# A change to a kernel

A Trainium2 kernel in raw Bass. Each change is traced through the code before it is run; then its result is given, and at the end why.

## The inputs

The reference program's inputs, by name, type and shape:

~~~text
x: float32 [2, 512, 512]
ctx_512: float32 [2, 1024, 128]
g_xattn: float32 [1]
g_ffn: float32 [1]
L0_xattn_Wq: float32 [2048, 512]
L0_xattn_w_kc_q: float32 [16, 128, 384]
L0_xattn_w_kc_kv: float32 [16, 128, 128]
L0_xattn_W_qr: float32 [16, 384, 64]
L0_xattn_W_kr: float32 [16, 128, 64]
L0_xattn_Wo: float32 [512, 2048]
L0_ffn_w1: float32 [2048, 512]
L0_ffn_g1: float32 [512]
L0_ffn_w2: float32 [2048, 512]
L0_ffn_g2: float32 [512]
L0_ffn_w3: float32 [512, 2048]
L0_ffn_g3: float32 [2048]
~~~

## The kernel

This version passes the check below. Parts that the changes do not touch are left out, as marked.

~~~python
from contextlib import ExitStack
import numpy as np
import concourse.bass as bass
from concourse import mybir
ALU = mybir.AluOpType
ACT = mybir.ActivationFunctionType
F32 = mybir.dt.float32
F32R = mybir.dt.float32r
BF16 = mybir.dt.bfloat16
FP8 = mybir.dt.float8e4
I32 = mybir.dt.int32
AX_X = mybir.AxisListType.X
P = 128
BATCH, SEQ, DIM = 2, 512, 512
LCTX, DC = 1024, 128
HEADS, HK, DCQ, R = 16, 128, 384, 64
FF = 2048
TOK = BATCH * SEQ
TT = TOK // P
ST = SEQ // P
LT = LCTX // P
DT = DIM // P
QT = DCQ // P
PAIRS = HEADS // 2
UNITS = 2 * HEADS
NF = 512
WPARTS = 4
WHALF = FF // 2
LN_EPS = 1e-05
RMS_EPS = 1e-08
QMAX = 127.0
MAGIC = 1.5 * 2.0 ** 23
ATANH_HALF = 0.5493061443340549
SCORE_STEP = {0: 0, 1: 1, 3: 2, 4: 3}
EXP_STEP = {s + 1: t for s, t in SCORE_STEP.items()}
INV_STEP = {s + 2: t for s, t in SCORE_STEP.items()}
PV_STEP = [[(1, 6)], [(1, 7)], [], [(0, 0), (0, 1)], [(0, 2)], [(0, 3)], [(0, 4)], [(0, 5)]]
ET_RING = 4
CTX_STEP = 2
WEIGHT_STEPS = {0: (2, 5), 1: (4,), 2: (2, 7), 3: (6,)}
WEIGHT_STEPS_LAST = {0: (2, 5, 7), 1: (4,), 2: (2, 4)}
SIDE = [
    {0: ("k", 2, 0), 1: ("k", 2, 1), 2: ("q", 1), 4: ("out", 1, 0), 5: ("out", 1, 1), 6: ("out", 1, 2), 7: ("out", 1, 3)},
    {1: ("m",), 2: ("k", 3, 0), 3: ("a",), 5: ("k", 3, 1), 6: ("b", 0), 7: ("b", 1)},
    {0: ("k", 0, 0), 1: ("k", 0, 1), 2: ("q", 0), 3: ("out", 0, 0), 5: ("out", 0, 1), 6: ("out", 0, 2), 7: ("out", 0, 3)},
    {2: ("k", 1, 0), 5: ("k", 1, 1)},
]
SIDE_LAST_2 = {3: ("out", 0, 0), 4: ("out", 0, 1), 5: ("out", 0, 2), 6: ("out", 0, 3)}
def side_tasks(w, first, last):
    def wanted(task):
        before = task[:2] == ("out", 1)
        behind = task[0] in ("m", "a") or task == ("q", 0) or task[0] == "k" and task[1] < 2
        return not (first and before or last and behind)
    side = SIDE_LAST_2 if last and w == 2 else SIDE[w]
    return {c: task for c, task in side.items() if wanted(task)}
PROLOGUE_TASKS = [("m",), ("a",), ("q", 0), ("k", 0, 0), ("k", 0, 1), ("k", 1, 0), ("k", 1, 1)]
def orders(first, last):
    seq = [t for w in range(4) for _, t in sorted(side_tasks(w, first, last).items())]
    skip = ST if first else 0
    return {t: i + skip for i, t in enumerate(seq)}
ORDER = {"first": orders(True, False), "mid": orders(False, False), "last": orders(False, True)}
SIDE_PER_PAIR = len(ORDER["mid"])
SIDE_BASE = len(PROLOGUE_TASKS) - ST
HI_KINDS = ("q", "k", "b")
HI_ORDER = {v: {t: i for i, t in enumerate([t for t in o if t[0] in HI_KINDS])} for v, o in ORDER.items()}
HI_PER_PAIR = len(HI_ORDER["mid"])
HI_BASE = sum(t[0] in HI_KINDS for t in PROLOGUE_TASKS)
def side_index(p, variant, task):
    return SIDE_PER_PAIR * p + (SIDE_BASE + ORDER[variant][task])
def hi_index(p, variant, task):
    return HI_PER_PAIR * p + (HI_BASE + HI_ORDER[variant][task])
def bank(w, c, side):
    return (w + 2 * c + side) % 3
def sides_until(p, variant, w, c):
    if c < 0:
        w, c = w - 1, c + LT
    order = ORDER[variant]
    first = min(order.values())
    count = sum(s <= c or v < w for v in range(w + 1) for s in side_tasks(v, variant == "first", variant == "last"))
    return SIDE_PER_PAIR * p + (SIDE_BASE + first + count)
KVT_BANK = (2, 0, 0, 1)
PRO_BANK = (0, 1, 1, 2, 0, 1, 2)
def build(nc, A):
    with ExitStack() as ctx:
        def sb(name, shape, dt=F32):
            return ctx.enter_context(nc.sbuf_tensor(name, shape, dt))
        def pst(name, shape, dt=F32):
            return ctx.enter_context(nc.psum_tensor(name, shape, dt))
        def sem(name):
            return ctx.enter_context(nc.semaphore(name))
# ... lines 91 to 94 left out
        E = sb("E", [P, 2, ST, LCTX])
# ... lines 96 to 119 left out
        def sa(name, shape, dt=F32):
            return att.enter_context(nc.sbuf_tensor(name, shape, dt))
# ... lines 122 to 125 left out
        kv_lo = sa("kv_lo", [P, BATCH, LT, DC], F32R)
        et_hi = sa("et_hi", [P, ET_RING, NF], F32R)
        et_lo = sa("et_lo", [P, ET_RING, NF], F32R)
        k_hi = sa("k_hi", [P, 2, LCTX], F32R)
        k_lo = sa("k_lo", [P, 2, LCTX], F32R)
        q_st = sa("q_st", [P, BATCH, 2, SEQ], F32R)
        ctx_hi = sa("ctx_hi", [P, 2, SEQ], F32R)
        ctx_lo = sa("ctx_lo", [P, 2, SEQ], F32R)
        a_sb = sa("a_sb", [P, DT, P])
        mz = sa("mz", [P, 2, P])
        b_hi = sa("b_hi", [P, 2, DIM], F32R)
        b_lo = sa("b_lo", [P, 2, DIM], F32R)
        wk_hi = sa("wk_hi", [P, 2, 2, R], F32R)
        wk_lo = sa("wk_lo", [P, 2, 2, R], F32R)
        wq_s = sa("wq_s", [P, 2, DIM])
        wkcq_s = sa("wkcq_s", [P, 2, QT, HK])
        wqr_s = sa("wqr_s", [P, 2, QT, R])
        wkv_s = sa("wkv_s", [P, 2, DC])
        wkr_s = sa("wkr_s", [P, 2, R])
# ... lines 145 to 176 left out
        ps_s = pst("ps_s", [P, 2, LCTX])
# ... lines 178 to 193 left out
        ln_var, ln_bias, rope_pool, kvlo_ready = (sem(n) for n in ("ln_var", "ln_bias", "rope_pool", "kvlo_ready"))
        kvhi_ready, kvt_psum, kvthi_ready, kvt_ready = (
            sem(n) for n in ("kvhi_ready", "kvt_psum", "kvthi_ready", "kvt_ready"))
        gate_ready, mz_zeroed = sem("gate_ready"), sem("mz_zeroed")
        side_done, side_hi, side_freed = sem("side_done"), sem("side_hi"), sem("side_freed")
        wkhi_ready, wk_ready = sem("wkhi_ready"), sem("wk_ready")
        scores_done, max_done, exp_done, inv_done, scaled = (
            sem(n) for n in ("scores_done", "max_done", "exp_done", "inv_done", "scaled"))
        et_done, ethi_done, et_split, pv_done, ctxhi_done, ctx_done = (
            sem(n) for n in ("et_done", "ethi_done", "et_split", "pv_done", "ctxhi_done", "ctx_done"))
        pool_passed, pe_passed = sem("pool_passed"), sem("pe_passed")
# ... lines 205 to 211 left out
        LAST_SIDE = SIDE_PER_PAIR * 7 + SIDE_BASE + len(ORDER["last"])
        def rope_parts(eng, b):
# ... lines 214 to 219 left out
            return (lambda: eng.tensor_tensor(pairs(rot, 0, half), pairs(kv_raw, half, DC), table(1, 0, half), ALU.mult),
                    lambda: eng.tensor_tensor(pairs(rot, half, DC), pairs(kv_raw, 0, half), table(1, half, DC), ALU.mult),
                    lambda: eng.tensor_tensor(pairs(kv_raw, 0, DC), pairs(kv_raw, 0, DC), table(0, 0, DC), ALU.mult),
                    lambda: eng.tensor_tensor(kv_raw[:, b, :, :], kv_raw[:, b, :, :], rot[:, b, :, :], ALU.add))
        def is0(p):
            return isinstance(p, int) and p == 0
        def next_unit(p, w):
            return (p, w + 1) if w < 3 else (p + 1, 0)
        def keys_index(p, variant, w):
            nw = (w + 1) % 4
            if nw == 1:
                if is0(p):
                    return len(PROLOGUE_TASKS) - 1
                return SIDE_PER_PAIR * p + (SIDE_BASE - SIDE_PER_PAIR + ORDER["mid"][("k", 1, 1)])
            return side_index(p, variant, ("k", 3, 1) if nw == 3 else ("q", nw // 2))
        y_ready, yg_ready, yam_ready, yms_ready, yms_scaled, yrms_ready, yfac_chain, q12_ready, ydeq_ready = (
            sem(n) for n in ("y_ready", "yg_ready", "yam_ready", "yms_ready", "yms_scaled", "yrms_ready",
                             "yfac_chain", "q12_ready", "ydeq_ready"))
# ... lines 238 to 247 left out
        HC = FF // NF
        HCH = 4
        T3_AT = (1, 2)
        def turn_at(t):
            return 3 if isinstance(t, int) and t == 0 else 0
# ... lines 253 to 279 left out
        def ffn_pool(pool):
            def ln2_root(i):
                cols = LN2_GROUPS[i]
                pool.wait_ge(ln2_var, i + 1)
                nc.gpsimd.tensor_tensor(ln2_rstd[:, cols], ln2_eps[:, cols], minus_half[:, cols], ALU.pow).then_inc(ln2_done, 1)
            def inv_root(ms, scaled_sem, ready_sem, n, out, t):
                pool.sem_inc(pool_passed, 1)
                nc.gpsimd.tensor_scalar(ms, ms, 1.0 / n, RMS_EPS, ALU.mult, ALU.add).then_inc(scaled_sem, 1)
                pool.wait_ge(scaled_sem, t + 1)
                nc.gpsimd.tensor_tensor(out, ms, minus_half[:, 0:1], ALU.pow).then_inc(ready_sem, 1)
            def normed(t, k):
                if not (isinstance(t, int) and t < 0):
                    pool.wait_ge(q12_ready, t + 1)
                pool.wait_ge(y_ready, t + 3)
                for i in range(2):
                    nc.gpsimd.tensor_tensor(yg[:, k, i, :], y_f[:, k, :], g12[:, i, :], ALU.mult).then_inc(yg_ready, 1)
                pool.wait_ge(yms_ready, t + 3)
                inv_root(y_ms[:, k:k + 1], yms_scaled, yrms_ready, DIM, y_rms[:, k:k + 1], t + 2)
            def step(t, k, mm=False, norm=False, turn=False, quant=False, out=False):
                if norm:
                    normed(t, k)
                for c in range(HC if mm else 0):
                    if mm:
                        cols = slice(c * NF, (c + 1) * NF)
                        if c == 0 and not (isinstance(t, int) and t < 2):
                            pool.wait_ge(q3_ready, t - 1)
                        pool.wait_ge(h_done, 4 * t + (c + 1))
                        nc.gpsimd.tensor_tensor(hg[:, k, cols], h_f[:, k, cols], g3[:, cols], ALU.mult).then_inc(hg_done, 1)
                if mm:
                    pool.wait_ge(hms_ready, t + 1)
                    inv_root(h_ms[:, k:k + 1], hms_scaled, hrms_ready, FF, h_rms[:, k:k + 1], t)
                if isinstance(t, int) and t == 0:
                    ln2_root(2)
            ln2_root(0)
            ln2_root(1)
            pool.wait_ge(ld_g, 48)
            normed(-2, 0)
            normed(-1, 1)
            ffn_steps(step, pool.Fori)
# ... lines 319 to 436 left out
                dve.wait_ge(side_freed, side_index(7, "last", ("out", 0, tiles[-1])) + 1)
# ... lines 438 to 602 left out
        def load_qw(sp, p):
            sp.dma_start(wkcq_s[:, :, :, :], A["wkcqT"][bass.ds(p, 1)].rearrange("o q h t k -> q (o h) t k")).then_inc(ld_qw, 16)
            sp.dma_start(wqr_s[:, :, :, :], A["wqr"][bass.ds(p, 1)].rearrange("o q h t r -> q (o h) t r")).then_inc(ld_qw, 16)
            sp.dma_start(wq_s[:, :, :], A["wq"][bass.ds(p, 1)].rearrange("o h k d -> k (o h) d")).then_inc(ld_qw, 16)
        def load_kr(sp, p):
            sp.dma_start(wkr_s[:, :, :], A["wkr"][bass.ds(p, 1)].rearrange("o h d r -> d (o h) r")).then_inc(ld_kr, 16)
        def sp_pair(sp, p, variant, part):
            if variant != "last":
                sp.wait_ge(side_done, 2 if is0(p) else SIDE_PER_PAIR * p + (SIDE_BASE - SIDE_PER_PAIR + ORDER["mid"][("a",)] + 1))
                load_qw(sp, p + 1)
                sp.wait_ge(wk_ready, 2 * p + 2)
                load_kr(sp, p + 1)
            if not is0(p):
                sp.wait_ge(side_done, SIDE_PER_PAIR * p + (SIDE_BASE - SIDE_PER_PAIR + ORDER["mid"][("b", 1)] + 1))
            sp.dma_start(wkv_s[:, :, :], A["wkv"][bass.ds(p, 1)].rearrange("o h k d -> k (o h) d")).then_inc(ld_bw, 16)
            sp.dma_start(wo_s[:, :, :], A["woT"][bass.ds(p, 1)].rearrange("o h k d -> k (o h) d")).then_inc(ld_bw, 16)
# ... lines 619 to 625 left out
        def _(sp):
            for b in range(BATCH):
                for t in (ST * b, ST * b + 2):
                    sp.dma_start(x_sb[:, t:t + 2, :], x_dram[:, t:t + 2, :]).then_inc(ld_x[b], 16)
                sp.dma_start(kv_raw[:, b, :, :], ctx_dram[:, b, :, :]).then_inc(ld_ctx[b], 16)
                if b == 0:
                    sp.dma_start(trig, trig_dram).then_inc(ld_ctx[0], 16)
            sp.wait_ge(kv_ready[0], 1)
            sp.wait_ge(kv_ready[1], 1)
            sp_pair(sp, 0, "first", 0)
            with sp.Fori(1, 4) as p:
                sp_pair(sp, p, "mid", p)
            with sp.Fori(4, 7) as p:
                sp_pair(sp, p, "mid", p - 4)
            sp_pair(sp, 7, "last", 3)
            ffn_sp(sp)
        def pool_unit(pool, p, w):
            for t in range(ST):
                e = E[:, w % 2, t, :]
                k = (w % 2) * ST + t
                pool.wait_ge(inv_done, 16 * p + (4 * w + t + 1))
                pool.sem_inc(pool_passed, 1)
                nc.gpsimd.tensor_scalar(e, e, rowinv[:, k:k + 1], 1.0, ALU.mult, ALU.mult).then_inc(scaled, 1)
        def pool_pair(pool, p, last=False):
            for w in range(4 - last):
                pool_unit(pool, *next_unit(p, w))
        @block.gpsimd
        def _(pool):
            pool.dma_start(g_raw[:, 0:1], A["g_x"].partition_broadcast(P)).then_inc(ld_gate, 16)
            pool.dma_start(g_raw[:, 1:2], A["g_f"].partition_broadcast(P)).then_inc(ld_gate, 16)
            for b in range(BATCH):
                cols = slice(ST * b, ST * b + ST)
                pool.wait_ge(ln_var, b + 1)
                nc.gpsimd.tensor_tensor(ln_rstd[:, cols], ln_eps[:, cols], minus_half[:, cols], ALU.pow).then_inc(pow_done, 1)
                if b == 0:
                    pool.wait_ge(ld_ctx[0], 32)
                    pool.wait_ge(ld_ctx[1], 16)
                    turn_a, turn_b, scale, add = rope_parts(nc.gpsimd, 1)
                    turn_a()
                    turn_b().then_inc(rope_pool, 1)
                    pool.wait_ge(rope_pool, 1)
                    scale().then_inc(rope_pool, 1)
                    pool.wait_ge(rope_pool, 2)
                    add().then_inc(kv_ready[1], 1)
            pool_unit(pool, 0, 0)
            pool_pair(pool, 0)
            with pool.Fori(1, 4) as p:
                pool_pair(pool, p)
            pool.wait_ge(w_taken, 24)
            nc.gpsimd.partition_all_reduce(w_tot, w_sum, P, bass.bass_isa.ReduceOp.add).then_inc(w_total, 1)
            with pool.Fori(4, 7) as p:
                pool_pair(pool, p)
            pool_pair(pool, 7, last=True)
            ffn_pool(pool)
        def side_matmuls(pe, p, variant, task, into, at=None):
            kind = task[0]
            q = p if at is not None else p + 1
            if kind == "m":
                pe.wait_ge(ld_qw, 48 * q + 48)
                if at is not None:
                    pe.wait_ge(mz_zeroed, 1)
                for h in range(2):
                    for t in range(QT):
                        rhs = wqr_s[:, h, t, :].rearrange("p (o r) -> p o r", o=1).broadcast_to([P, 2, R])
                        last = nc.tensor.matmul(into[:, h * P:(h + 1) * P].rearrange("p (o r) -> p o r", o=2),
                                                wkcq_s[:, h, t, :], rhs, start=(t == 0), stop=(t == QT - 1))
            elif kind == "a":
                pe.wait_ge(side_freed, 1 if at is not None else side_index(p, variant, ("m",)) + 1)
                for c in range(DT):
                    for h in range(2):
                        last = nc.tensor.matmul(into[:, c * P:(c + 1) * P], wq_s[:, h, c * P:(c + 1) * P],
                                                mz[:, h, :], start=(h == 0), stop=(h == 1))
            elif kind == "k":
                _, w, j = task
                b, h = divmod(w, 2)
                if at is not None:
                    pe.wait_ge(wk_ready, h + 1)
                    pe.wait_ge(kvt_ready, 2 * b + 2)
                elif w < 2:
                    pe.wait_ge(wk_ready, 2 * p + (2 + h + 1))
                cols = slice(j * NF, (j + 1) * NF)
                wh = wk_hi[:, h, :, :].rearrange("p a r -> p (a r)")
                wl = wk_lo[:, h, :, :].rearrange("p a r -> p (a r)")
                nc.tensor.matmul(into, wh, kvT_hi[:, b, cols], start=True, stop=False)
                nc.tensor.matmul(into, wl, kvT_hi[:, b, cols], start=False, stop=False)
                last = nc.tensor.matmul(into, wh, kvT_lo[:, b, cols], start=False, stop=True)
            elif kind == "q":
                b = task[1]
                if at is not None:
                    pe.wait_ge(side_freed, 2)
                    pe.wait_ge(xnt_copied, ST)
                for c in range(DT):
                    last = nc.tensor.matmul(into, a_sb[:, c, :], xnT[:, c, b * SEQ:(b + 1) * SEQ],
                                            start=(c == 0), stop=(c == DT - 1))
            elif kind == "b":
                h = task[1]
                pe.wait_ge(ld_bw, 32 * p + 32)
                last = nc.tensor.matmul(into, wkv_s[:, h, :], wo_s[:, h, :], start=True, stop=True)
            else:
                _, b, s = task
                pe.wait_ge(ctx_done, 4 * p + 2 if b == 0 else 4 * p)
                cols = slice(s * P, (s + 1) * P)
                for h in range(2):
                    nc.tensor.matmul(into, ctx_hi[:, h, cols], b_hi[:, h, :], start=(h == 0), stop=False)
                    nc.tensor.matmul(into, ctx_lo[:, h, cols], b_hi[:, h, :], start=False, stop=False)
                    last = nc.tensor.matmul(into, ctx_hi[:, h, cols], b_lo[:, h, :], start=False, stop=(h == 1))
            last.then_inc(side_done, 1)
        def score_matmuls(pe, p, w, t):
            if not (is0(p) and w == 0 and t < 2):
                pe.wait_ge(exp_done, 16 * p + (4 * w + t - 1))
            b, h = divmod(w, 2)
            lhsT = q_st[:, b, h, t * P:(t + 1) * P]
            for j in range(2):
                cols = slice(j * NF, (j + 1) * NF)
                nc.tensor.matmul(ps_s[:, t % 2, cols], lhsT, k_hi[:, w % 2, cols], start=True, stop=False)
                last = nc.tensor.matmul(ps_s[:, t % 2, cols], lhsT, k_lo[:, w % 2, cols], start=False, stop=True)
            last.then_inc(scores_done, 1)
        def pv_matmuls(pe, p, w, c):
            pe.wait_ge(et_split, 32 * p + (8 * w + c + 1))
            if c == 0 and not (is0(p) and w == 0):
                pe.wait_ge(ctx_done, 4 * p + w)
            b = w // 2
            nc.tensor.matmul(ps_ctx[:, :], kv_hi[:, b, c, :], et_hi[:, c % ET_RING, :], start=(c == 0), stop=False)
            nc.tensor.matmul(ps_ctx[:, :], kv_lo[:, b, c, :], et_hi[:, c % ET_RING, :], start=False, stop=False)
            nc.tensor.matmul(ps_ctx[:, :], kv_hi[:, b, c, :], et_lo[:, c % ET_RING, :], start=False, stop=(c == LT - 1))\
                .then_inc(pv_done, 1)
        def pe_pair(pe, p, variant):
            for w in range(4):
                tasks = side_tasks(w, variant == "first", variant == "last")
                for c in range(LT):
                    if c == 0:
                        pe.wait_ge(scaled, 16 * p + (4 * w + 4))
                    if is0(p) and w == 0 and c < 2:
                        pe.wait_ge(side_freed, len(PROLOGUE_TASKS))
                        pe.wait_ge(kvt_ready, 4)
                    else:
                        pe.wait_ge(side_freed, sides_until(p, variant, w, c - 2))
                    if not (is0(p) and w == 0 and c < 3):
                        pe.wait_ge(et_split, 32 * p + (8 * w + c - (1 if w == 0 and c < 2 else 2)))
                    into = ps_b[:, bank(w, c, 0), :]
                    for s in range(ST):
                        last = nc.tensor.transpose(into[:, s * P:(s + 1) * P],
                                                   E[:, w % 2, s, c * P:(c + 1) * P], ident[:, :])
                    last.then_inc(et_done, 1)
                    if c in tasks:
                        if not (is0(p) and w == 0 and c == 0):
                            pe.wait_ge(et_split, 32 * p + (8 * w + c))
                        if not (is0(p) and w == 0 and c < 3) and tasks[c] != ("a",):
                            pe.wait_ge(side_freed, sides_until(p, variant, w, c - 3))
                        side_matmuls(pe, p, variant, tasks[c], ps_b[:, bank(w, c, 1), :])
                    if c in SCORE_STEP and not (variant == "last" and w == 3):
                        if c == 0:
                            pe.wait_ge(side_freed, keys_index(p, variant, w) + 1)
                        score_matmuls(pe, *next_unit(p, w), SCORE_STEP[c])
                    for back, tile in PV_STEP[c]:
                        if not (variant == "first" and w < back):
                            pv_matmuls(pe, *((p, w - back) if w >= back else (p - 1, 3)), tile)
# ... lines 783 to 796 left out
        def _(pe):
            def task(i):
                side_matmuls(pe, 0, "first", PROLOGUE_TASKS[i], ps_b[:, PRO_BANK[i], :], at=i)
            def turn_kv(g):
                b, half = divmod(g, 2)
                pe.wait_ge(kv_ready[b], 1)
                if g == 1:
                    pe.wait_ge(side_freed, 1)
                for l in range(4):
                    last = nc.tensor.transpose(ps_b[:, KVT_BANK[g], l * P:(l + 1) * P], kv_raw[:, b, 4 * half + l, :], ident[:, :])
                last.then_inc(kvt_psum, 1)
            def turn_x(t, into):
                pe.wait_ge(xn_ready, t + 1)
                for c in range(DT):
                    last = nc.tensor.transpose(into[:, c * P:(c + 1) * P], xn[:, t // ST, t % ST, c * P:(c + 1) * P], ident[:, :])
                last.then_inc(xnt_psum, 1)
            pe.wait_ge(ld_const, 16)
            for t in range(ST):
                turn_x(t, ps_s4[:, t, :])
            task(0)
            task(1)
            turn_kv(0)
            turn_kv(1)
            task(2)
            for i in (3, 4):
                pe.wait_ge(kvt_ready, i - 2)
                task(i)
            pe.wait_ge(side_freed, 5)
            for t in range(ST):
                score_matmuls(pe, 0, 0, t)
                if t < 2:
                    pe.wait_ge(side_freed, 3 + t)
                    task(5 + t)
                if t == 2:
                    for g in (2, 3):
                        pe.wait_ge(side_freed, g + 3)
                        turn_kv(g)
            turn_x(ST, ps_ctx)
            pe.wait_ge(exp_done, 3)
            turn_x(ST + 1, ps_s4[:, 0, :])
            turn_x(ST + 2, ps_s4[:, 1, :])
            pe.wait_ge(xnt_copied, ST + 1)
            turn_x(ST + 3, ps_ctx)
            pe.wait_ge(xnt_copied, TT)
            pe_pair(pe, 0, "first")
            with pe.Fori(1, 4) as p:
                pe_pair(pe, p, "mid")
            with pe.Fori(4, 7) as p:
                pe_pair(pe, p, "mid")
            pe_pair(pe, 7, "last")
            for back, tile in PV_STEP[0] + PV_STEP[1]:
                pv_matmuls(pe, 7, 3, tile)
            ffn_pe(pe)
        def copy_act(out, in_):
            return nc.scalar.activation(out, in_, ACT.Copy)
        def side_high(act, p, variant, task, bank_in, at=None):
            idx = side_index(p, variant, task) if at is None else at
            act.wait_ge(side_done, idx + 1)
            kind = task[0]
            if kind == "k":
                _, w, j = task
                last = copy_act(k_hi[:, w % 2, j * NF:(j + 1) * NF], bank_in)
            elif kind == "q":
                b = task[1]
                copy_act(q_st[0:R, b, 0, :], bank_in[0:R, :])
                last = copy_act(q_st[R:2 * R, b, 1, :], bank_in[R:2 * R, :])
            else:
                last = copy_act(b_hi[:, task[1], :], bank_in)
            last.then_inc(side_hi, 1)
        def wk_high(act, h, ready):
            act.wait_ge(ld_kr, ready)
            copy_act(wk_hi[:, h, :, :], wkr_s[:, h, :].rearrange("p (o r) -> p o r", o=1).broadcast_to([P, 2, R]))\
                .then_inc(wkhi_ready, 1)
        def exp_tile(act, p, w, t):
            act.wait_ge(max_done, 16 * p + (4 * w + t + 1))
            k = (w % 2) * ST + t
            nc.scalar.activation(E[:, w % 2, t, :], ps_s[:, t % 2, :], ACT.Exp, bias=negmax[:, k:k + 1],
                                 accum_out=rowsum[:, k:k + 1]).then_inc(exp_done, 1)
        def ctx_high(act, p, w):
            act.wait_ge(pv_done, 32 * p + (8 * w + 8))
            copy_act(ctx_hi[:, w % 2, :], ps_ctx[:, :]).then_inc(ctxhi_done, 1)
        def sum_half(act, p, g, part):
            j, half = divmod(g, 2)
            if not (is0(p) and g == 0):
                act.wait_ge(w_taken, 6 * p + g)
            act.wait_ge(ld_w[half], 48 * p + 16 * (j + 1))
            at = part * 2 + (8 * j + half)
            nc.scalar.activation(w_neg[:, :], w_stage[:, half, :], ACT.Abs, accum_out=w_sum[:, bass.ds(at, 1)])\
                .then_inc(w_taken, 1)
        def act_pair(act, p, variant, mode, part):
            g = 0
            for w in range(4):
                tasks = side_tasks(w, variant == "first", variant == "last")
                for c in range(LT):
                    if c == CTX_STEP and w:
                        ctx_high(act, p, w - 1)
                    elif c == CTX_STEP and variant != "first":
                        ctx_high(act, p - 1, 3)
                    act.wait_ge(et_done, 32 * p + (8 * w + c + 1))
                    copy_act(et_hi[:, c % ET_RING, :], ps_b[:, bank(w, c, 0), :]).then_inc(ethi_done, 1)
                    late = c in tasks and tasks[c][0] == "q"
                    if c in tasks and tasks[c][0] in HI_KINDS and not late:
                        side_high(act, p, variant, tasks[c], ps_b[:, bank(w, c, 1), :])
                    if c in EXP_STEP and not (variant == "last" and w == 3):
                        exp_tile(act, *next_unit(p, w), EXP_STEP[c])
                    if late:
                        side_high(act, p, variant, tasks[c], ps_b[:, bank(w, c, 1), :])
                    if c == 5 and w in (1, 2) and variant != "last":
                        wk_high(act, w - 1, 16 * p + 32)
                    if c in WEIGHT_STEPS.get(w, ()) and mode == "sum":
                        sum_half(act, p, g, part)
                        g += 1
                    if variant == "last":
                        ffn_act_early(act, w, c)
        @block.scalar
        def _(act):
            act.dma_start(ident[:, :], A["ident"]).then_inc(ld_const, 16)
            load_qw(act, 0)
            load_kr(act, 0)
            act.wait_ge(ld_gate, 32)
            nc.scalar.activation(g_tanh, g_raw, ACT.Tanh).then_inc(gate_ready, 1)
            wk_high(act, 0, 16)
            wk_high(act, 1, 16)
            def task(i):
                side_high(act, 0, "first", PROLOGUE_TASKS[i], ps_b[:, PRO_BANK[i], :], at=i)
            def kvt_high(g):
                b, half = divmod(g, 2)
                act.wait_ge(kvt_psum, g + 1)
                copy_act(kvT_hi[:, b, half * NF:(half + 1) * NF], ps_b[:, KVT_BANK[g], :]).then_inc(kvthi_ready, 1)
            def kv_high(b):
                act.wait_ge(kv_ready[b], 1)
                copy_act(kv_hi[:, b, :, :], kv_raw[:, b, :, :]).then_inc(kvhi_ready, 1)
            def xnt_copy(t, bank_in):
                act.wait_ge(xnt_psum, t + 1)
                copy_act(xnT[:, :, t * P:(t + 1) * P], bank_in.rearrange("p (c s) -> p c s", c=DT)).then_inc(xnt_copied, 1)
# ... lines 932 to 938 left out
            for t in range(ST):
                if t == 0:
                    act.wait_ge(kvlo_ready, 1)
                exp_tile(act, 0, 0, t)
                if t < 2:
                    task(5 + t)
                if t in (1, 2):
                    act.wait_ge(ln_bias, 1)
                    for u in (ST, ST + 1) if t == 1 else (ST + 2, ST + 3):
# ... lines 948 to 951 left out
                    kvt_high(3)
            for t, bank_in in zip(range(ST, TT), (ps_ctx[:, :], ps_s4[:, 0, :], ps_s4[:, 1, :], ps_ctx[:, :])):
                xnt_copy(t, bank_in)
            kv_high(1)
            act_pair(act, 0, "first", "sum", 0)
            with act.Fori(1, 4) as p:
                act_pair(act, p, "mid", "sum", p)
# ... lines 959 to 963 left out
        def lo_part(out, full, hi):
            return nc.vector.tensor_tensor(out, full, hi.bitcast(F32), ALU.subtract)
        def side_low(dve, p, variant, task, bank_in, at=None, hi_at=None):
            kind = task[0]
            if kind in HI_KINDS:
                dve.wait_ge(side_hi, (hi_index(p, variant, task) if at is None else hi_at) + 1)
            else:
                dve.wait_ge(side_done, (side_index(p, variant, task) if at is None else at) + 1)
            if kind == "m":
                nc.vector.tensor_copy(mz[:, 0, 0:R], bank_in[:, 0:R])
                last = nc.vector.tensor_copy(mz[:, 1, R:P], bank_in[:, P:P + R])
            elif kind == "a":
                last = nc.vector.tensor_copy(a_sb[:, :, :].rearrange("p c r -> p (c r)"), bank_in)
            elif kind == "k":
                _, w, j = task
                cols = slice(j * NF, (j + 1) * NF)
                last = lo_part(k_lo[:, w % 2, cols], bank_in, k_hi[:, w % 2, cols])
            elif kind == "q":
                b = task[1]
                lo_part(q_st[R:P, b, 0, :], bank_in[0:R, :], q_st[0:R, b, 0, :])
                last = lo_part(q_st[0:R, b, 1, :], bank_in[R:P, :], q_st[R:P, b, 1, :])
            elif kind == "b":
                last = lo_part(b_lo[:, task[1], :], bank_in, b_hi[:, task[1], :])
            else:
                x = x_sb[:, ST * task[1] + task[2], :]
                last = nc.vector.scalar_tensor_tensor(x, bank_in, g_tanh[:, 0:1], x, ALU.mult, ALU.add)
            last.then_inc(side_freed, 1)
        def wk_low(dve, h, ready):
            dve.wait_ge(wkhi_ready, ready)
            nc.vector.tensor_tensor(wk_lo[:, h, :, :], wkr_s[:, h, :].rearrange("p (o r) -> p o r", o=1).broadcast_to([P, 2, R]),
                                    wk_hi[:, h, :, :].bitcast(F32), ALU.subtract).then_inc(wk_ready, 1)
        def max_tile(dve, p, w, t):
            dve.wait_ge(scores_done, 16 * p + (4 * w + t + 1))
            k = (w % 2) * ST + t
            nc.vector.tensor_reduce(negmax[:, k:k + 1], ps_s[:, t % 2, :], AX_X, ALU.max, negate=True).then_inc(max_done, 1)
        def inv_tile(dve, p, w, t):
            dve.wait_ge(exp_done, 16 * p + (4 * w + t + 1))
            k = (w % 2) * ST + t
            nc.vector.reciprocal(rowinv[:, k:k + 1], rowsum[:, k:k + 1]).then_inc(inv_done, 1)
# ... lines 1003 to 1012 left out
        def quant_end(dve, p, g, part):
            j, half = divmod(g, 2)
            nc.vector.scalar_tensor_tensor(w_tern[:, :], w_stage[:, half, :], w_thr[:, j:j + 1], w_neg[:, :],
                                           ALU.is_gt, ALU.subtract, saturate=False).then_inc(w_tern_ready, 1)
            dve.wait_ge(w_tern_ready, 6 * p + (g - 24 + 1))
            at = part * (FF // 4) + (j * WPARTS * FF // 4 + half * WHALF // 4)
            nc.vector.tensor_copy(wq8_words[:, bass.ds(at, WHALF // 4)], w_tern[:, :].bitcast(I32)).then_inc(w_taken, 1)
        def dve_pair(dve, p, variant, mode, part):
            g = 0
            for w in range(4):
                tasks = side_tasks(w, variant == "first", variant == "last")
                scores = not (variant == "last" and w == 3)
                for c in range(LT):
                    quant = c in (WEIGHT_STEPS_LAST if variant == "last" else WEIGHT_STEPS).get(w, ()) and mode == "quant"
                    if quant:
                        quant_start(dve, p, g)
                        dve.wait_ge(w_neg_ready, 6 * p + (g - 24 + 1))
                    if c == CTX_STEP and w:
                        ctx_low(dve, p, w - 1)
                    elif c == CTX_STEP and variant != "first":
                        ctx_low(dve, p - 1, 3)
                    dve.wait_ge(ethi_done, 32 * p + (8 * w + c + 1))
                    lo_part(et_lo[:, c % ET_RING, :], ps_b[:, bank(w, c, 0), :], et_hi[:, c % ET_RING, :]).then_inc(et_split, 1)
                    if c in INV_STEP and scores:
                        inv_tile(dve, *next_unit(p, w), INV_STEP[c])
                    late = c in tasks and tasks[c][0] == "q"
                    if c in tasks and not late:
                        side_low(dve, p, variant, tasks[c], ps_b[:, bank(w, c, 1), :])
                    if c in SCORE_STEP and scores:
                        max_tile(dve, *next_unit(p, w), SCORE_STEP[c])
                    if c == 5 and w in (1, 2) and variant != "last":
                        wk_low(dve, w - 1, 2 * p + (2 + w))
                    if quant:
                        quant_end(dve, p, g, part)
                        g += 1
                    if variant == "last":
                        ffn_dve_early(dve, w, c)
                    if late:
                        side_low(dve, p, variant, tasks[c], ps_b[:, bank(w, c, 1), :])
        @block.vector
        def _(dve):
# ... lines 1054 to 1070 left out
            def task(i):
                side_low(dve, 0, "first", PROLOGUE_TASKS[i], ps_b[:, PRO_BANK[i], :], at=i, hi_at=i - 2)
            def kvt_low(g):
                b, hf = divmod(g, 2)
                cols = slice(hf * NF, (hf + 1) * NF)
                dve.wait_ge(kvthi_ready, g + 1)
                lo_part(kvT_lo[:, b, cols], ps_b[:, KVT_BANK[g], :], kvT_hi[:, b, cols]).then_inc(kvt_ready, 1)
            def kv_low(b):
                dve.wait_ge(kvhi_ready, b + 1)
                lo_part(kv_lo[:, b, :, :], kv_raw[:, b, :, :], kv_hi[:, b, :, :]).then_inc(kvlo_ready, 1)
# ... lines 1081 to 1090 left out
            add().then_inc(kv_ready[0], 1)
            task(0)
            task(1)
            wk_low(dve, 0, 1)
            wk_low(dve, 1, 2)
            kvt_low(0)
            kvt_low(1)
            kv_low(0)
# ... lines 1099 to 1106 left out
            nc.vector.scalar_tensor_tensor(ln_nbias[:, ST:], ln_mv[:, ST:, 0], -1.0, ln_rstd[:, ST:], ALU.mult, ALU.mult)\
                .then_inc(ln_bias, 1)
            inv_tile(dve, 0, 0, 0)
            task(5)
            max_tile(dve, 0, 0, 2)
            inv_tile(dve, 0, 0, 1)
            task(6)
            max_tile(dve, 0, 0, 3)
            inv_tile(dve, 0, 0, 2)
            kvt_low(2)
            kvt_low(3)
            inv_tile(dve, 0, 0, 3)
            kv_low(1)
            dve_pair(dve, 0, "first", "sum", 0)
            with dve.Fori(1, 4) as p:
                dve_pair(dve, p, "mid", "sum", p)
            dve.wait_ge(w_total, 1)
            nc.vector.tensor_reduce(w_mean, w_tot.rearrange("p (j c) -> p j c", j=3), AX_X, ALU.add).then_inc(thr_chain, 1)
            dve.wait_ge(thr_chain, 1)
            nc.vector.tensor_scalar(w_mean, w_mean, 1.0 / (DIM * FF), None, ALU.mult).then_inc(thr_chain, 1)
            dve.wait_ge(thr_chain, 2)
            nc.vector.tensor_scalar(w_thr, w_mean, RMS_EPS, ATANH_HALF, ALU.add, ALU.mult)
# ... lines 1129 to 1141 left out
def kernel(**inputs):
# ... lines 1143 to 1164 left out
    aps = {k[3:]: nc.dram_tensor(k, v.shape, mybir.dt.from_np(v.dtype), kind="ExternalInput").ap() for k, v in arrays.items()}
    aps["out"] = nc.dram_tensor("out", (TOK, DIM), F32, kind="ExternalOutput").ap()
# ... lines 1167 to 1170 left out
~~~

## The check

Each version is built for the chip and then run in the instruction-level simulator with its race detector on. The run must end, and the outputs must be finite and agree with the reference within bounds. A version can fail by a data race, a semaphore race, a deadlock, NaN or inf, wrong values, a read of memory that it has not written, or a refusal by the build. The simulator fills memory that was never written with NaN and refuses most reads of bytes that still belong to an earlier tile.

## Change 1, to the kernel above

~~~diff
--- before.py
+++ after.py
@@ -40,16 +40,16 @@
 WEIGHT_STEPS = {0: (2, 5), 1: (4,), 2: (2, 7), 3: (6,)}
 WEIGHT_STEPS_LAST = {0: (2, 5, 7), 1: (4,), 2: (2, 4)}
 SIDE = [
-    {0: ("k", 2, 0), 1: ("k", 2, 1), 2: ("q", 1), 4: ("out", 1, 0), 5: ("out", 1, 1), 6: ("out", 1, 2), 7: ("out", 1, 3)},
-    {1: ("m",), 2: ("k", 3, 0), 3: ("a",), 5: ("k", 3, 1), 6: ("b", 0), 7: ("b", 1)},
-    {0: ("k", 0, 0), 1: ("k", 0, 1), 2: ("q", 0), 3: ("out", 0, 0), 5: ("out", 0, 1), 6: ("out", 0, 2), 7: ("out", 0, 3)},
+    {3: ("out", 1, 0), 4: ("out", 1, 1), 5: ("q", 1), 6: ("out", 1, 2), 7: ("out", 1, 3)},
+    {1: ("m",), 3: ("a",), 5: ("b", 0), 6: ("b", 1)},
+    {0: ("k", 0, 0), 1: ("k", 0, 1), 3: ("out", 0, 0), 4: ("out", 0, 1), 5: ("q", 0), 6: ("out", 0, 2), 7: ("out", 0, 3)},
     {2: ("k", 1, 0), 5: ("k", 1, 1)},
 ]
 SIDE_LAST_2 = {3: ("out", 0, 0), 4: ("out", 0, 1), 5: ("out", 0, 2), 6: ("out", 0, 3)}
 def side_tasks(w, first, last):
     def wanted(task):
         before = task[:2] == ("out", 1)
-        behind = task[0] in ("m", "a") or task == ("q", 0) or task[0] == "k" and task[1] < 2
+        behind = task[0] in ("m", "a", "k") or task == ("q", 0)
         return not (first and before or last and behind)
     side = SIDE_LAST_2 if last and w == 2 else SIDE[w]
     return {c: task for c, task in side.items() if wanted(task)}
@@ -78,8 +78,8 @@
     first = min(order.values())
     count = sum(s <= c or v < w for v in range(w + 1) for s in side_tasks(v, variant == "first", variant == "last"))
     return SIDE_PER_PAIR * p + (SIDE_BASE + first + count)
-KVT_BANK = (2, 0, 0, 1)
-PRO_BANK = (0, 1, 1, 2, 0, 1, 2)
+KVT_BANK = (2, 0, 1, 2)
+PRO_BANK = (0, 1, 1, 2, 0, 0, 1)
 def build(nc, A):
     with ExitStack() as ctx:
         def sb(name, shape, dt=F32):
@@ -126,17 +126,16 @@
         kv_lo = sa("kv_lo", [P, BATCH, LT, DC], F32R)
         et_hi = sa("et_hi", [P, ET_RING, NF], F32R)
         et_lo = sa("et_lo", [P, ET_RING, NF], F32R)
-        k_hi = sa("k_hi", [P, 2, LCTX], F32R)
-        k_lo = sa("k_lo", [P, 2, LCTX], F32R)
-        q_st = sa("q_st", [P, BATCH, 2, SEQ], F32R)
+        k_st = sa("k_st", [P, BATCH, 2, LCTX], F32R)
+        q_st = sa("q_st", [P, 2, 2, SEQ], F32R)
         ctx_hi = sa("ctx_hi", [P, 2, SEQ], F32R)
         ctx_lo = sa("ctx_lo", [P, 2, SEQ], F32R)
         a_sb = sa("a_sb", [P, DT, P])
         mz = sa("mz", [P, 2, P])
         b_hi = sa("b_hi", [P, 2, DIM], F32R)
         b_lo = sa("b_lo", [P, 2, DIM], F32R)
-        wk_hi = sa("wk_hi", [P, 2, 2, R], F32R)
-        wk_lo = sa("wk_lo", [P, 2, 2, R], F32R)
+        wk_hi = sa("wk_hi", [P, 2, R], F32R)
+        wk_lo = sa("wk_lo", [P, 2, R], F32R)
         wq_s = sa("wq_s", [P, 2, DIM])
         wkcq_s = sa("wkcq_s", [P, 2, QT, HK])
         wqr_s = sa("wqr_s", [P, 2, QT, R])
@@ -197,6 +196,7 @@
         gate_ready, mz_zeroed = sem("gate_ready"), sem("mz_zeroed")
         side_done, side_hi, side_freed = sem("side_done"), sem("side_hi"), sem("side_freed")
         wkhi_ready, wk_ready = sem("wkhi_ready"), sem("wk_ready")
+        q_doubled = sem("q_doubled")
         scores_done, max_done, exp_done, inv_done, scaled = (
             sem(n) for n in ("scores_done", "max_done", "exp_done", "inv_done", "scaled"))
         et_done, ethi_done, et_split, pv_done, ctxhi_done, ctx_done = (
@@ -225,13 +225,6 @@
             return isinstance(p, int) and p == 0
         def next_unit(p, w):
             return (p, w + 1) if w < 3 else (p + 1, 0)
-        def keys_index(p, variant, w):
-            nw = (w + 1) % 4
-            if nw == 1:
-                if is0(p):
-                    return len(PROLOGUE_TASKS) - 1
-                return SIDE_PER_PAIR * p + (SIDE_BASE - SIDE_PER_PAIR + ORDER["mid"][("k", 1, 1)])
-            return side_index(p, variant, ("k", 3, 1) if nw == 3 else ("q", nw // 2))
         y_ready, yg_ready, yam_ready, yms_ready, yms_scaled, yrms_ready, yfac_chain, q12_ready, ydeq_ready = (
             sem(n) for n in ("y_ready", "yg_ready", "yam_ready", "yms_ready", "yms_scaled", "yrms_ready",
                              "yfac_chain", "q12_ready", "ydeq_ready"))
@@ -610,7 +603,7 @@
             if variant != "last":
                 sp.wait_ge(side_done, 2 if is0(p) else SIDE_PER_PAIR * p + (SIDE_BASE - SIDE_PER_PAIR + ORDER["mid"][("a",)] + 1))
                 load_qw(sp, p + 1)
-                sp.wait_ge(wk_ready, 2 * p + 2)
+                sp.wait_ge(wk_ready, p + 1)
                 load_kr(sp, p + 1)
             if not is0(p):
                 sp.wait_ge(side_done, SIDE_PER_PAIR * p + (SIDE_BASE - SIDE_PER_PAIR + ORDER["mid"][("b", 1)] + 1))
@@ -646,9 +639,19 @@
                 pool.wait_ge(inv_done, 16 * p + (4 * w + t + 1))
                 pool.sem_inc(pool_passed, 1)
                 nc.gpsimd.tensor_scalar(e, e, rowinv[:, k:k + 1], 1.0, ALU.mult, ALU.mult).then_inc(scaled, 1)
-        def pool_pair(pool, p, last=False):
+        def double_queries(pool, n):
+            pool.wait_ge(side_freed, n)
+            pool.sem_inc(pool_passed, 1)
+            nc.gpsimd.tensor_copy(q_st[R:P, 0, 1, :], q_st[0:R, 0, 1, :])
+            nc.gpsimd.tensor_copy(q_st[0:R, 1, 1, :], q_st[R:P, 1, 1, :]).then_inc(q_doubled, 1)
+        def pool_pair(pool, p, variant):
+            last = variant == "last"
             for w in range(4 - last):
                 pool_unit(pool, *next_unit(p, w))
+                if w == 0:
+                    double_queries(pool, side_index(p, variant, ("q", 1)) + 1)
+                elif w == 2 and not last:
+                    double_queries(pool, side_index(p, variant, ("q", 0)) + 1)
         @block.gpsimd
         def _(pool):
             pool.dma_start(g_raw[:, 0:1], A["g_x"].partition_broadcast(P)).then_inc(ld_gate, 16)
@@ -667,15 +670,16 @@
                     scale().then_inc(rope_pool, 1)
                     pool.wait_ge(rope_pool, 2)
                     add().then_inc(kv_ready[1], 1)
+                    double_queries(pool, PROLOGUE_TASKS.index(("q", 0)) + 1)
             pool_unit(pool, 0, 0)
-            pool_pair(pool, 0)
+            pool_pair(pool, 0, "first")
             with pool.Fori(1, 4) as p:
-                pool_pair(pool, p)
+                pool_pair(pool, p, "mid")
             pool.wait_ge(w_taken, 24)
             nc.gpsimd.partition_all_reduce(w_tot, w_sum, P, bass.bass_isa.ReduceOp.add).then_inc(w_total, 1)
             with pool.Fori(4, 7) as p:
-                pool_pair(pool, p)
-            pool_pair(pool, 7, last=True)
+                pool_pair(pool, p, "mid")
+            pool_pair(pool, 7, "last")
             ffn_pool(pool)
         def side_matmuls(pe, p, variant, task, into, at=None):
             kind = task[0]
@@ -696,16 +700,13 @@
                         last = nc.tensor.matmul(into[:, c * P:(c + 1) * P], wq_s[:, h, c * P:(c + 1) * P],
                                                 mz[:, h, :], start=(h == 0), stop=(h == 1))
             elif kind == "k":
-                _, w, j = task
-                b, h = divmod(w, 2)
+                _, b, j = task
+                pe.wait_ge(wk_ready, 1 if at is not None else p + 2)
                 if at is not None:
-                    pe.wait_ge(wk_ready, h + 1)
                     pe.wait_ge(kvt_ready, 2 * b + 2)
-                elif w < 2:
-                    pe.wait_ge(wk_ready, 2 * p + (2 + h + 1))
                 cols = slice(j * NF, (j + 1) * NF)
-                wh = wk_hi[:, h, :, :].rearrange("p a r -> p (a r)")
-                wl = wk_lo[:, h, :, :].rearrange("p a r -> p (a r)")
+                wh = wk_hi[:, :, :].rearrange("p a r -> p (a r)")
+                wl = wk_lo[:, :, :].rearrange("p a r -> p (a r)")
                 nc.tensor.matmul(into, wh, kvT_hi[:, b, cols], start=True, stop=False)
                 nc.tensor.matmul(into, wl, kvT_hi[:, b, cols], start=False, stop=False)
                 last = nc.tensor.matmul(into, wh, kvT_lo[:, b, cols], start=False, stop=True)
@@ -734,11 +735,11 @@
             if not (is0(p) and w == 0 and t < 2):
                 pe.wait_ge(exp_done, 16 * p + (4 * w + t - 1))
             b, h = divmod(w, 2)
-            lhsT = q_st[:, b, h, t * P:(t + 1) * P]
             for j in range(2):
                 cols = slice(j * NF, (j + 1) * NF)
-                nc.tensor.matmul(ps_s[:, t % 2, cols], lhsT, k_hi[:, w % 2, cols], start=True, stop=False)
-                last = nc.tensor.matmul(ps_s[:, t % 2, cols], lhsT, k_lo[:, w % 2, cols], start=False, stop=True)
+                for part in range(2):
+                    last = nc.tensor.matmul(ps_s[:, t % 2, cols], q_st[:, h, part, t * P:(t + 1) * P],
+                                            k_st[:, b, h, cols], start=(part == 0), stop=(part == 1))
             last.then_inc(scores_done, 1)
         def pv_matmuls(pe, p, w, c):
             pe.wait_ge(et_split, 32 * p + (8 * w + c + 1))
@@ -774,8 +775,9 @@
                             pe.wait_ge(side_freed, sides_until(p, variant, w, c - 3))
                         side_matmuls(pe, p, variant, tasks[c], ps_b[:, bank(w, c, 1), :])
                     if c in SCORE_STEP and not (variant == "last" and w == 3):
-                        if c == 0:
-                            pe.wait_ge(side_freed, keys_index(p, variant, w) + 1)
+                        if c == 0 and w % 2:
+                            pe.wait_ge(side_freed, side_index(p, variant, ("q", (w + 1) // 2 % 2)) + 1)
+                            pe.wait_ge(q_doubled, 2 * p + (w + 3) // 2)
                         score_matmuls(pe, *next_unit(p, w), SCORE_STEP[c])
                     for back, tile in PV_STEP[c]:
                         if not (variant == "first" and w < back):
@@ -822,21 +824,20 @@
                 pe.wait_ge(kvt_ready, i - 2)
                 task(i)
             pe.wait_ge(side_freed, 5)
+            pe.wait_ge(q_doubled, 1)
             for t in range(ST):
                 score_matmuls(pe, 0, 0, t)
-                if t < 2:
-                    pe.wait_ge(side_freed, 3 + t)
-                    task(5 + t)
-                if t == 2:
-                    for g in (2, 3):
-                        pe.wait_ge(side_freed, g + 3)
-                        turn_kv(g)
+                if t == 1:
+                    turn_kv(2)
+                    turn_kv(3)
             turn_x(ST, ps_ctx)
             pe.wait_ge(exp_done, 3)
             turn_x(ST + 1, ps_s4[:, 0, :])
             turn_x(ST + 2, ps_s4[:, 1, :])
             pe.wait_ge(xnt_copied, ST + 1)
             turn_x(ST + 3, ps_ctx)
+            task(5)
+            task(6)
             pe.wait_ge(xnt_copied, TT)
             pe_pair(pe, 0, "first")
             with pe.Fori(1, 4) as p:
@@ -854,19 +855,21 @@
             act.wait_ge(side_done, idx + 1)
             kind = task[0]
             if kind == "k":
-                _, w, j = task
-                last = copy_act(k_hi[:, w % 2, j * NF:(j + 1) * NF], bank_in)
+                _, b, j = task
+                cols = slice(j * NF, (j + 1) * NF)
+                copy_act(k_st[0:R, b, 0, cols], bank_in[0:R, :])
+                last = copy_act(k_st[R:P, b, 1, cols], bank_in[R:P, :])
             elif kind == "q":
-                b = task[1]
-                copy_act(q_st[0:R, b, 0, :], bank_in[0:R, :])
-                last = copy_act(q_st[R:2 * R, b, 1, :], bank_in[R:2 * R, :])
+                copy_act(q_st[0:R, 0, 0, :], bank_in[0:R, :])
+                copy_act(q_st[R:P, 1, 0, :], bank_in[R:P, :])
+                copy_act(q_st[R:P, 0, 0, :], bank_in[0:R, :])
+                last = copy_act(q_st[0:R, 1, 0, :], bank_in[R:P, :])
             else:
                 last = copy_act(b_hi[:, task[1], :], bank_in)
             last.then_inc(side_hi, 1)
-        def wk_high(act, h, ready):
+        def wk_high(act, ready):
             act.wait_ge(ld_kr, ready)
-            copy_act(wk_hi[:, h, :, :], wkr_s[:, h, :].rearrange("p (o r) -> p o r", o=1).broadcast_to([P, 2, R]))\
-                .then_inc(wkhi_ready, 1)
+            copy_act(wk_hi[:, :, :], wkr_s[:, :, :]).then_inc(wkhi_ready, 1)
         def exp_tile(act, p, w, t):
             act.wait_ge(max_done, 16 * p + (4 * w + t + 1))
             k = (w % 2) * ST + t
@@ -901,8 +904,8 @@
                         exp_tile(act, *next_unit(p, w), EXP_STEP[c])
                     if late:
                         side_high(act, p, variant, tasks[c], ps_b[:, bank(w, c, 1), :])
-                    if c == 5 and w in (1, 2) and variant != "last":
-                        wk_high(act, w - 1, 16 * p + 32)
+                    if c == 5 and w == 1 and variant != "last":
+                        wk_high(act, 16 * p + 32)
                     if c in WEIGHT_STEPS.get(w, ()) and mode == "sum":
                         sum_half(act, p, g, part)
                         g += 1
@@ -915,8 +918,7 @@
             load_kr(act, 0)
             act.wait_ge(ld_gate, 32)
             nc.scalar.activation(g_tanh, g_raw, ACT.Tanh).then_inc(gate_ready, 1)
-            wk_high(act, 0, 16)
-            wk_high(act, 1, 16)
+            wk_high(act, 16)
             def task(i):
                 side_high(act, 0, "first", PROLOGUE_TASKS[i], ps_b[:, PRO_BANK[i], :], at=i)
             def kvt_high(g):
@@ -940,8 +942,6 @@
                 if t == 0:
                     act.wait_ge(kvlo_ready, 1)
                 exp_tile(act, 0, 0, t)
-                if t < 2:
-                    task(5 + t)
                 if t in (1, 2):
                     act.wait_ge(ln_bias, 1)
                     for u in (ST, ST + 1) if t == 1 else (ST + 2, ST + 3):
@@ -952,6 +952,8 @@
                     kvt_high(3)
             for t, bank_in in zip(range(ST, TT), (ps_ctx[:, :], ps_s4[:, 0, :], ps_s4[:, 1, :], ps_ctx[:, :])):
                 xnt_copy(t, bank_in)
+            task(5)
+            task(6)
             kv_high(1)
             act_pair(act, 0, "first", "sum", 0)
             with act.Fori(1, 4) as p:
@@ -975,23 +977,22 @@
             elif kind == "a":
                 last = nc.vector.tensor_copy(a_sb[:, :, :].rearrange("p c r -> p (c r)"), bank_in)
             elif kind == "k":
-                _, w, j = task
+                _, b, j = task
                 cols = slice(j * NF, (j + 1) * NF)
-                last = lo_part(k_lo[:, w % 2, cols], bank_in, k_hi[:, w % 2, cols])
+                lo_part(k_st[R:P, b, 0, cols], bank_in[0:R, :], k_st[0:R, b, 0, cols])
+                last = lo_part(k_st[0:R, b, 1, cols], bank_in[R:P, :], k_st[R:P, b, 1, cols])
             elif kind == "q":
-                b = task[1]
-                lo_part(q_st[R:P, b, 0, :], bank_in[0:R, :], q_st[0:R, b, 0, :])
-                last = lo_part(q_st[0:R, b, 1, :], bank_in[R:P, :], q_st[R:P, b, 1, :])
+                lo_part(q_st[0:R, 0, 1, :], bank_in[0:R, :], q_st[0:R, 0, 0, :])
+                last = lo_part(q_st[R:P, 1, 1, :], bank_in[R:P, :], q_st[R:P, 1, 0, :])
             elif kind == "b":
                 last = lo_part(b_lo[:, task[1], :], bank_in, b_hi[:, task[1], :])
             else:
                 x = x_sb[:, ST * task[1] + task[2], :]
                 last = nc.vector.scalar_tensor_tensor(x, bank_in, g_tanh[:, 0:1], x, ALU.mult, ALU.add)
             last.then_inc(side_freed, 1)
-        def wk_low(dve, h, ready):
+        def wk_low(dve, ready):
             dve.wait_ge(wkhi_ready, ready)
-            nc.vector.tensor_tensor(wk_lo[:, h, :, :], wkr_s[:, h, :].rearrange("p (o r) -> p o r", o=1).broadcast_to([P, 2, R]),
-                                    wk_hi[:, h, :, :].bitcast(F32), ALU.subtract).then_inc(wk_ready, 1)
+            lo_part(wk_lo[:, :, :], wkr_s[:, :, :], wk_hi[:, :, :]).then_inc(wk_ready, 1)
         def max_tile(dve, p, w, t):
             dve.wait_ge(scores_done, 16 * p + (4 * w + t + 1))
             k = (w % 2) * ST + t
@@ -1040,8 +1041,8 @@
                         side_low(dve, p, variant, tasks[c], ps_b[:, bank(w, c, 1), :])
                     if c in SCORE_STEP and scores:
                         max_tile(dve, *next_unit(p, w), SCORE_STEP[c])
-                    if c == 5 and w in (1, 2) and variant != "last":
-                        wk_low(dve, w - 1, 2 * p + (2 + w))
+                    if c == 5 and w == 1 and variant != "last":
+                        wk_low(dve, p + 2)
                     if quant:
                         quant_end(dve, p, g, part)
                         g += 1
@@ -1091,8 +1092,7 @@
             add().then_inc(kv_ready[0], 1)
             task(0)
             task(1)
-            wk_low(dve, 0, 1)
-            wk_low(dve, 1, 2)
+            wk_low(dve, 1)
             kvt_low(0)
             kvt_low(1)
             kv_low(0)
@@ -1107,15 +1107,15 @@
             nc.vector.scalar_tensor_tensor(ln_nbias[:, ST:], ln_mv[:, ST:, 0], -1.0, ln_rstd[:, ST:], ALU.mult, ALU.mult)\
                 .then_inc(ln_bias, 1)
             inv_tile(dve, 0, 0, 0)
-            task(5)
             max_tile(dve, 0, 0, 2)
             inv_tile(dve, 0, 0, 1)
-            task(6)
             max_tile(dve, 0, 0, 3)
             inv_tile(dve, 0, 0, 2)
             kvt_low(2)
             kvt_low(3)
             inv_tile(dve, 0, 0, 3)
+            task(5)
+            task(6)
             kv_low(1)
             dve_pair(dve, 0, "first", "sum", 0)
             with dve.Fori(1, 4) as p:
~~~

### Trace

1. Hunks in order.
- `SIDE`: k tasks now per batch; q moves to c=5; `behind` covers all k. Touches `ORDER`, side indices, `ps_b` banks.
- `KVT_BANK`, `PRO_BANK`: new prologue banks.
- `k_st` [P,2,2,1024] replaces `k_hi`/`k_lo`; `q_st` is indexed (head, part); `wk_hi`/`wk_lo` shrink.
- New semaphore `q_doubled`; `keys_index` removed.
- SP: `wk_ready` wait becomes `p + 1`.
- Pool: `double_queries` copies `q_st` halves.
- PE: k task, `score_matmuls`, score waits, prologue order.
- ACT: `side_high`, `wk_high`, tasks 5 and 6 moved.
- DVE: `side_low`, `wk_low`, tasks 5 and 6 moved.

2. Counts. The mid order is w0: out10=0, out11=1, q1=2, out12=3, out13=4; w1: m=5, a=6, b0=7, b1=8; w2: k00=9, k01=10, out00=11, out01=12, q0=13, out02=14, out03=15; w3: k10=16, k11=17. `SIDE_PER_PAIR`=18, `SIDE_BASE`=3. In "first", q1 gets 0+4, index 7, right after the seven prologue tasks; m gets 1+4=5, equal to mid. The numbering is continuous. Hi tasks: 8 per pair, `HI_BASE`=5, first q1 has hi index 5 after q0 and four k tasks.

3. Arithmetic. The k bank holds head 0 on partitions 0:64 and head 1 on 64:128. `k_st[:, b, 0]` is [hi; lo], `k_st[:, b, 1]` is [lo; hi]. `q_st[:, h, 0]` is hi on both halves, `q_st[:, h, 1]` is lo on both halves after doubling. Two parts give (qhi+qlo)·(khi+klo). The values match.

4. Space and legality. `k_st` adds 8 KiB per partition, `wk` gives back 1 KiB; the total cannot be formed from the printed lines. The partition-shifted ACT copies start at 0 or 64, and each `lo_part` in `side_low` has one PSUM and one SBUF input starting on the same partition. The Pool `tensor_copy` is SBUF to SBUF with input and output 64 partitions apart, into F32R; whether that is accepted, the Trainium skill does not say. It stays an open risk of refusal.

5. Prologue banks. Sequence on `ps_b`: m b0, a b1, kv0 b2, kv1 b0, q0 b1, k00 b2, k01 b0, then kv2 b1, kv3 b2, k10 b0, k11 b1. `turn_kv(2)` and `turn_kv(3)` follow `pe.wait_ge(side_freed, 5)`, which frees banks 1 and 2. Task 5 (bank 0) is covered by the same wait, task 6 (bank 1) by `kvt_ready >= 4`. The first transposes wait for `side_freed >= 7`. Banks are closed.

6. Prologue deadlock? Pool's `double_queries` waits `side_freed >= 3`, placed before `pool.wait_ge(ln_var, 2)` is served. DVE task 2 lies in left-out lines 1099 to 1106, with `ln_bias` after it; its order against `pow_done` is not printed, so this rests unjudged. PE task 5 needs `kvt_ready >= 4`: DVE `kvt_low(2/3)` needs ACT `kvt_high`, which needs PE's turns at t=1, earlier than before. `inv_tile(0,0,3)` needs only scores already issued. ACT `task(5)` follows `xnt_copy(7)`, PE `task(5)` follows `turn_x(7)`. No cycle in the printed lines.

7. Steady-state progress. At p=0, w=1, c=0 PE waits `side_freed >= 8` and `q_doubled >= 2`. Pool gives the second increment after `pool_unit(0,1)`, whose `inv_done` comes at w0 c=2,3,5,6; DVE's q1 lands at the end of w0 c=5. At w=3 the wait is 2p+3, given after unit (p,3) and q0 of w2 c=5. Per pair two increments plus one prologue: p=1 waits 4 and 5, p=7 waits 16 only. Each increment needs a q task that PE issues after the earlier wait, so the counts are unambiguous. `wk_ready` reaches p+2 at w1 c=5, before k00 at w2 c=0.

8. Is `q_st` overwritten under a reader? `q_st` lost its batch index. During w0, scores of unit (p,1) read `q_st[:, 1]` at c=0,1,3,4. ACT writes `q_st` after `side_done` of q1, a matmul issued at c=5. The Trainium skill, page "PSUM — Partial Sum Buffer", states that matmuls start and complete in program order, so that increment follows the c=4 scores. ACT also passed `max_done` for that tile in `exp_tile` at c=5, since `late` puts `side_high` after it. DVE and Pool follow through `side_hi` and `side_freed`. Earlier Pool accesses are ordered by `q_doubled`, waited by PE before those scores. The same holds for q0 at w2 c=5.

9. New ACT neighbours: the four q copies write disjoint regions, and `side_hi` rides on the last. DVE reads `q_st[0:R, 0, 0]` and `q_st[R:P, 1, 0]`, the first two copies, after `side_hi`; the same page calls the ScalarE queue strict FIFO. The two Pool copies touch h=0 and h=1, disjoint bytes, but `q_doubled` rides only on the second. The Trainium skill, page "GPSIMD Engine Reference", warns that consecutive Pool instructions are no barrier between cores; an instruction completes when all eight cores finish, each core after its share of the earlier one. This remains a moderate risk, as the first copy writes partitions 64:128 without its own increment.

10. `k_st` hazards. k00/k01 at w2 c=0,1 overwrite `k_st[:, 0]`, last read by unit (p,1) scores in w0: ordered by `side_done`. k10/k11 at w3 c=2,5 overwrite `k_st[:, 1]`, last read by unit (p,3) in w2: ordered. Reads: unit (p+1,0) in w3 waits q0 index 13, past k00/k01. Unit (p,1) at w0 c=0 has no wait now, but reads the same batch 0 keys and queries already awaited. Unit (p,2) at w1 waits q1, which follows the previous pair's k11 on DVE; unit (p,3) reuses them. For p=0, tasks 5 and 6 precede index 7.

11. Side banks. The side bank at (w,c) equals the transpose bank at c-1 and c+2 and the side bank at c-3; (w+2c+1)%3. The generic waits `et_split >= 8w+c` and `sides_until(c-3)`, `sides_until(c-2)` cover these. The exception is task a, which skips the c-3 wait and waits for m instead: a at w1 c=3 has bank (1+6+1)%3=2; the prior side use of bank 2: w0 c=5 gives 11%3=2 (q1), covered by m's later index. Across w: side (w,6) has bank (w+13)%3=(w+1)%3, equal to transpose (w+1,0), which waits `sides_until(w,6)`. Side (w,7) bank w%3 equals transpose (w+1,1), waiting c=7. Late q at c=5 is freed before transpose c=7 by `sides_until(5)`.

12. b tasks and weights. b0 moved to w1 c=5, overwriting `b_hi[:, 0]`, last read by out13 at w0 c=7 on PE earlier. `ld_bw` needs SP to pass `wk_ready >= p+1` (previous pair) and the previous b1: available. `wk_high` at w1 c=5 overwrites `wk_hi`, read by k11 of the previous pair, whose `side_done` ACT has awaited. `load_kr(p+1)` waits `wk_low` of the current weights. q1 at w0 c=5 reads `a_sb` before a at w1 c=3 rewrites it; q0 at w2 follows. In "last", w0 keeps q1, and `LAST_SIDE` is computed from `ORDER`. Outs at w0 c=3 wait `ctx_done >= 4p`, given at c=2.

13. Weighing. No certain fault appears in the printed lines. The riskiest new access is the shared `q_st` rewrite, closed by `act.wait_ge(side_done, idx + 1)` and `pe.wait_ge(q_doubled, ...)`. Open risks, in order of meeting: build refusal for 7 KiB more SBUF or for the shifted Pool copy, then a prologue cycle through unprinted DVE lines. The forecast is a pass with moderate confidence.

Verdict before the run: it passes the check (chance of passing: 62 in 100).

### Result

The version failed with a data race.

~~~text
RaceCondition: Serialization hazard (Pool instruction with Q7 core 4 writing SBUF partitions 64-79 then Pool instruction with Q7 core 0 writing SBUF partitions 64-79): the earlier instruction is Pool instruction #12 and engine Pool is only synchronized with Pool instructions through #11 when the current instruction issues; two Q7 cores both reading, or both writing, the same 16 SBUF partitions at the same time can corrupt data and hang the Pool engine (seen on trn2 hardware). Make the Pool engine wait for the earlier instruction's completion before it issues the current one.
Earlier instruction:
I-334 :  PL TensorTensor wait:S[rope_pool]>=2 out=[dt.float32@E_set+4096:[[8192, 128], [1, 1024]]] in=[dt.float32@E_set+4096:[[8192, 128], [1, 1024]], dt.float32@E_set+5120:[[8192, 128], [1, 1024]]] op=AluOpType.add  update:S[kv1_ready]++1
Current instruction:
I-337 :  PL TensorCopy out=[dt.float32r@q_st_set+131584:[[2048, 64], [1, 512]]] in=[dt.float32r@q_st_set+512:[[2048, 64], [1, 512]]] 
~~~

## Trying a fix

The message pairs Pool instruction #12, `add()` on all 128 partitions of `kv_raw` (I-334), with the first `nc.gpsimd.tensor_copy` of `double_queries` (I-337). Cores count from an operand's start partition, so partitions 64-79 belong to core 4 in the add but to core 0 in the copy into `q_st[R:P, 0, 1, :]`. Pool has waited only through #11: `side_freed` says nothing of the add. The new half-range copies set this off. The same slip stands after each `pool_unit` before a doubling, and after every doubling, where the next full-range instruction puts core 4 back on 64-79. The two copies agree with each other: core k serves the same partitions in both. Pool must wait for its own completions on both sides; inside `double_queries` that covers all three calls.

~~~diff
--- before.py
+++ after.py
@@ -640,9 +640,11 @@
                 pool.sem_inc(pool_passed, 1)
                 nc.gpsimd.tensor_scalar(e, e, rowinv[:, k:k + 1], 1.0, ALU.mult, ALU.mult).then_inc(scaled, 1)
-        def double_queries(pool, n):
+        def double_queries(pool, n, prior, count, turn):
+            pool.wait_ge(prior, count)
             pool.wait_ge(side_freed, n)
             pool.sem_inc(pool_passed, 1)
             nc.gpsimd.tensor_copy(q_st[R:P, 0, 1, :], q_st[0:R, 0, 1, :])
             nc.gpsimd.tensor_copy(q_st[0:R, 1, 1, :], q_st[R:P, 1, 1, :]).then_inc(q_doubled, 1)
+            pool.wait_ge(q_doubled, turn)
         def pool_pair(pool, p, variant):
             last = variant == "last"
@@ -650,7 +652,7 @@
                 pool_unit(pool, *next_unit(p, w))
                 if w == 0:
-                    double_queries(pool, side_index(p, variant, ("q", 1)) + 1)
+                    double_queries(pool, side_index(p, variant, ("q", 1)) + 1, scaled, 16 * p + 8, 2 * p + 2)
                 elif w == 2 and not last:
-                    double_queries(pool, side_index(p, variant, ("q", 0)) + 1)
+                    double_queries(pool, side_index(p, variant, ("q", 0)) + 1, scaled, 16 * p + 16, 2 * p + 3)
         @block.gpsimd
         def _(pool):
@@ -671,5 +673,5 @@
                     pool.wait_ge(rope_pool, 2)
                     add().then_inc(kv_ready[1], 1)
-                    double_queries(pool, PROLOGUE_TASKS.index(("q", 0)) + 1)
+                    double_queries(pool, PROLOGUE_TASKS.index(("q", 0)) + 1, kv_ready[1], 1, 1)
             pool_unit(pool, 0, 0)
             pool_pair(pool, 0, "first")
~~~

Before each doubling Pool waits for `kv_ready[1]` at 1, or `scaled` at `16 * p + 8` or `16 * p + 16`, the totals after units (p,1) and (p,3). Afterwards it waits for `q_doubled` at 1, `2 * p + 2` or `2 * p + 3`, the counts that PE uses. Pool waits only for instructions it already issued, so these waits add no cycle. The first copy relies on the second's increment, as `turn_a` relies on `turn_b`. A later fault in unprinted prologue lines remains possible; a pass is likelier. Chance of passing: 80 in 100.

The patched version passed the check.

The run confirms that the Pool waits clear the message and that copies and rest pass the check; the patched version was not run on a chip. The patch cures the fault and keeps the change whole. "after every doubling" is too wide: inside `pool_pair`, the next unit's `inv_done` already follows PE's `q_doubled` wait, so those trailing waits add no new order. After the prologue call the printed lines show no other order before the `ln_rstd` pow; the lines that raise `ln_var` are left out, so whether that wait is needed cannot be settled here. No wait was tested alone.

## Why change 1 failed

The deciding rule comes from the message: two Q7 cores may not both write, or both read, the same 16 partitions at once, whatever the tensors. The Trainium skill, page "GPSIMD Engine Reference", states that consecutive Pool instructions are no barrier between cores. Before the change the add was followed by the unshifted `ln_rstd` pow, so each core kept its partitions. The message reports corruption and hangs on trn2, so on a chip the failing version could give wrong data or hang; it was not run there.

The trace in hindsight. Step 9 cited the right warning but tested it only on the pair of copies: "The two Pool copies touch h=0 and h=1, disjoint bytes". It never looked at the instruction before the copies, although the diff prints `add().then_inc(kv_ready[1], 1)` directly above `double_queries(...)`. Step 4 saw the 64-partition shift and filed it under build refusal. No step tested the other neighbours for this hazard: the `tensor_scalar` of `pool_unit` before a doubling, and the second `ln_rstd` pow after the first one. Step 13's "No certain fault appears in the printed lines" is therefore false: the diff prints the add and the copy, and the only wait between them is on `side_freed`.

The pair that step 9 feared is harmless, since core k serves the same partitions in both copies; the lone `q_doubled` increment stays in the patched version, which passed. So does the Pool wait of step 6, and no cycle showed.

Step 4's "`k_st` adds 8 KiB" is false: 2·2·1024·4 B is 16 KiB, equal to `k_hi` plus `k_lo`, so SBUF shrinks by 1 KiB and step 13's "7 KiB more" never existed.

To carry over. When a change adds a Pool instruction, count from each operand's start partition which core reads and which core writes each 16 partitions. Where two Pool instructions give the same 16 partitions to different cores, both to write or both to read, check that the later one is ordered after the earlier one's completion, by a wait or an explicit drain on Pool or through another engine, even where the tensors are unrelated.
